# Layer 1 of the tower computed unit-major in four blocks of 128, so the transpose of its result, with its copy and timeline step, goes away

A Trainium2 kernel in raw Bass, reviewed for correctness before it was run.

## The reference

~~~python
import numpy as np
import jax
import jax.numpy as jnp
def _softmax(x, axis=-1):
    return jax.nn.softmax(x, axis=axis)
def _gelu(x):
    return jax.nn.gelu(x, approximate=True)
def _silu(x):
    return jax.nn.silu(x)
def _sigmoid(x):
    return jax.nn.sigmoid(x)
def _layernorm(x, axis=-1, eps=1e-05):
    m = jnp.mean(x, axis=axis, keepdims=True)
    v = jnp.var(x, axis=axis, keepdims=True)
    return (x - m) / jnp.sqrt(v + eps)
def _scatter_add(tgt, idx, src, axis=0):
    return tgt.at[idx].add(src)
def _segment_sum(src, seg, n):
    return jax.ops.segment_sum(src, seg, n)
kernel_name = 'mk_dlrm_tower_d1_rec_r8_766735'
def setup_inputs(seed: int=0):
    np.random.seed(seed)
    _w = jnp.asarray
    def _rec_inputs():
        import jax
        import jax.numpy as jnp
        _tk = jax.random.key(seed)
        ids = jnp.stack([jax.random.randint(jax.random.fold_in(_tk, 200 + f), (512,), 0, v, jnp.int32) for f, v in enumerate([12500, 125000, 1250, 12500, 1000, 1000, 1000, 12500, 12500, 1250, 12500, 1250, 1000, 1250, 1250, 1250, 1000, 12500, 1250, 12500, 12500, 1250, 1250, 1000, 1250, 1250])], axis=1)
        tbl_0 = 0.05 * jax.random.normal(jax.random.fold_in(_tk, 500 + 0), (12500, 128), jnp.float32)
        tbl_1 = 0.05 * jax.random.normal(jax.random.fold_in(_tk, 500 + 1), (125000, 128), jnp.float32)
        tbl_2 = 0.05 * jax.random.normal(jax.random.fold_in(_tk, 500 + 2), (1250, 128), jnp.float32)
        tbl_3 = 0.05 * jax.random.normal(jax.random.fold_in(_tk, 500 + 3), (12500, 128), jnp.float32)
        tbl_4 = 0.05 * jax.random.normal(jax.random.fold_in(_tk, 500 + 4), (1000, 128), jnp.float32)
        tbl_5 = 0.05 * jax.random.normal(jax.random.fold_in(_tk, 500 + 5), (1000, 128), jnp.float32)
        tbl_6 = 0.05 * jax.random.normal(jax.random.fold_in(_tk, 500 + 6), (1000, 128), jnp.float32)
        tbl_7 = 0.05 * jax.random.normal(jax.random.fold_in(_tk, 500 + 7), (12500, 128), jnp.float32)
        tbl_8 = 0.05 * jax.random.normal(jax.random.fold_in(_tk, 500 + 8), (12500, 128), jnp.float32)
        tbl_9 = 0.05 * jax.random.normal(jax.random.fold_in(_tk, 500 + 9), (1250, 128), jnp.float32)
        tbl_10 = 0.05 * jax.random.normal(jax.random.fold_in(_tk, 500 + 10), (12500, 128), jnp.float32)
        tbl_11 = 0.05 * jax.random.normal(jax.random.fold_in(_tk, 500 + 11), (1250, 128), jnp.float32)
        tbl_12 = 0.05 * jax.random.normal(jax.random.fold_in(_tk, 500 + 12), (1000, 128), jnp.float32)
        tbl_13 = 0.05 * jax.random.normal(jax.random.fold_in(_tk, 500 + 13), (1250, 128), jnp.float32)
        tbl_14 = 0.05 * jax.random.normal(jax.random.fold_in(_tk, 500 + 14), (1250, 128), jnp.float32)
        tbl_15 = 0.05 * jax.random.normal(jax.random.fold_in(_tk, 500 + 15), (1250, 128), jnp.float32)
        tbl_16 = 0.05 * jax.random.normal(jax.random.fold_in(_tk, 500 + 16), (1000, 128), jnp.float32)
        tbl_17 = 0.05 * jax.random.normal(jax.random.fold_in(_tk, 500 + 17), (12500, 128), jnp.float32)
        tbl_18 = 0.05 * jax.random.normal(jax.random.fold_in(_tk, 500 + 18), (1250, 128), jnp.float32)
        tbl_19 = 0.05 * jax.random.normal(jax.random.fold_in(_tk, 500 + 19), (12500, 128), jnp.float32)
        tbl_20 = 0.05 * jax.random.normal(jax.random.fold_in(_tk, 500 + 20), (12500, 128), jnp.float32)
        tbl_21 = 0.05 * jax.random.normal(jax.random.fold_in(_tk, 500 + 21), (1250, 128), jnp.float32)
        tbl_22 = 0.05 * jax.random.normal(jax.random.fold_in(_tk, 500 + 22), (1250, 128), jnp.float32)
        tbl_23 = 0.05 * jax.random.normal(jax.random.fold_in(_tk, 500 + 23), (1000, 128), jnp.float32)
        tbl_24 = 0.05 * jax.random.normal(jax.random.fold_in(_tk, 500 + 24), (1250, 128), jnp.float32)
        tbl_25 = 0.05 * jax.random.normal(jax.random.fold_in(_tk, 500 + 25), (1250, 128), jnp.float32)
        _rk = jax.random.fold_in(_tk, 7)
        r_dense = -0.000520686 + 1.00062 * jax.random.normal(jax.random.fold_in(_rk, 101), (512, 128), jnp.float32)
        W_top1 = 0.0456912 * jax.random.normal(jax.random.fold_in(_tk, 801), (479, 512), jnp.float32)
        W_top2 = 0.0441942 * jax.random.normal(jax.random.fold_in(_tk, 802), (512, 256), jnp.float32)
        W_top3 = 0.0625 * jax.random.normal(jax.random.fold_in(_tk, 803), (256, 1), jnp.float32)
        b_top1 = jnp.zeros((512,), jnp.float32)
        b_top2 = jnp.zeros((256,), jnp.float32)
        return (r_dense, ids, tbl_0, tbl_1, tbl_2, tbl_3, tbl_4, tbl_5, tbl_6, tbl_7, tbl_8, tbl_9, tbl_10, tbl_11, tbl_12, tbl_13, tbl_14, tbl_15, tbl_16, tbl_17, tbl_18, tbl_19, tbl_20, tbl_21, tbl_22, tbl_23, tbl_24, tbl_25, W_top1, b_top1, W_top2, b_top2, W_top3)
    r_dense, ids, tbl_0, tbl_1, tbl_2, tbl_3, tbl_4, tbl_5, tbl_6, tbl_7, tbl_8, tbl_9, tbl_10, tbl_11, tbl_12, tbl_13, tbl_14, tbl_15, tbl_16, tbl_17, tbl_18, tbl_19, tbl_20, tbl_21, tbl_22, tbl_23, tbl_24, tbl_25, W_top1, b_top1, W_top2, b_top2, W_top3 = _rec_inputs()
    def _L0_rec_setup():
        import jax, jax.numpy as jnp
        import numpy as np
        B, NUM_EMBS, D = (2048, 26, 128)
        key = jax.random.key(seed)
        k1, k2 = jax.random.split(key)
        dense = jax.random.normal(k1, (B, D), dtype=jnp.float32)
        embs = jax.random.normal(k2, (B, NUM_EMBS, D), dtype=jnp.float32)
        return {'dense': dense, 'embs': embs}
    _L0_rec_all = _L0_rec_setup()
    _L0_rec_in = {k: v for k, v in _L0_rec_all.items() if k in ()}
    del _L0_rec_all
    return {'r_dense': r_dense, 'ids': ids, 'tbl_0': tbl_0, 'tbl_1': tbl_1, 'tbl_2': tbl_2, 'tbl_3': tbl_3, 'tbl_4': tbl_4, 'tbl_5': tbl_5, 'tbl_6': tbl_6, 'tbl_7': tbl_7, 'tbl_8': tbl_8, 'tbl_9': tbl_9, 'tbl_10': tbl_10, 'tbl_11': tbl_11, 'tbl_12': tbl_12, 'tbl_13': tbl_13, 'tbl_14': tbl_14, 'tbl_15': tbl_15, 'tbl_16': tbl_16, 'tbl_17': tbl_17, 'tbl_18': tbl_18, 'tbl_19': tbl_19, 'tbl_20': tbl_20, 'tbl_21': tbl_21, 'tbl_22': tbl_22, 'tbl_23': tbl_23, 'tbl_24': tbl_24, 'tbl_25': tbl_25, 'W_top1': W_top1, 'b_top1': b_top1, 'W_top2': W_top2, 'b_top2': b_top2, 'W_top3': W_top3}
def reference(r_dense, ids, tbl_0, tbl_1, tbl_2, tbl_3, tbl_4, tbl_5, tbl_6, tbl_7, tbl_8, tbl_9, tbl_10, tbl_11, tbl_12, tbl_13, tbl_14, tbl_15, tbl_16, tbl_17, tbl_18, tbl_19, tbl_20, tbl_21, tbl_22, tbl_23, tbl_24, tbl_25, W_top1, b_top1, W_top2, b_top2, W_top3):
    import jax
    import jax.numpy as jnp
    def _L0_rec_ref(dense, embs):
        import jax, jax.numpy as jnp
        import numpy as np
        B, NUM_EMBS, D = (2048, 26, 128)
        T = jnp.concatenate([dense[:, None, :], embs], axis=1)
        N = T.shape[1]
        Z = jnp.einsum('bnd,bmd->bnm', T, T)
        iu0, iu1 = jnp.triu_indices(N, k=1)
        return Z[:, iu0, iu1]
    e = jnp.stack([tbl_0[ids[:, 0]], tbl_1[ids[:, 1]], tbl_2[ids[:, 2]], tbl_3[ids[:, 3]], tbl_4[ids[:, 4]], tbl_5[ids[:, 5]], tbl_6[ids[:, 6]], tbl_7[ids[:, 7]], tbl_8[ids[:, 8]], tbl_9[ids[:, 9]], tbl_10[ids[:, 10]], tbl_11[ids[:, 11]], tbl_12[ids[:, 12]], tbl_13[ids[:, 13]], tbl_14[ids[:, 14]], tbl_15[ids[:, 15]], tbl_16[ids[:, 16]], tbl_17[ids[:, 17]], tbl_18[ids[:, 18]], tbl_19[ids[:, 19]], tbl_20[ids[:, 20]], tbl_21[ids[:, 21]], tbl_22[ids[:, 22]], tbl_23[ids[:, 23]], tbl_24[ids[:, 24]], tbl_25[ids[:, 25]]], axis=1)
    z = _L0_rec_ref(r_dense, e)
    z = z.reshape(z.shape[0], -1)
    h = jnp.concatenate([z, r_dense], axis=1)
    h = jnp.maximum(h @ W_top1 + b_top1, 0.0)
    h = jnp.maximum(h @ W_top2 + b_top2, 0.0)
    y = h @ W_top3
    return y
_drawn_inputs = setup_inputs
def setup_inputs(seed=0):
    import zlib
    import numpy as np
    out = dict(_drawn_inputs(seed))
    spreads = {'b_top1': (0.0, 0.1), 'b_top2': (0.0, 0.1)}
    factors = {}
    for name, (base, spread) in spreads.items():
        noise = np.random.default_rng([zlib.crc32(name.encode()), seed]).standard_normal(out[name].shape)
        drawn = base * np.exp(spread * noise) if base else spread * noise
        out[name] = jnp.asarray(drawn.astype(out[name].dtype))
    for name, factor in factors.items():
        out[name] = (out[name] * factor).astype(out[name].dtype)
    return out
~~~

## The kernel before

This version passed the check below.

~~~python
from contextlib import ExitStack
import concourse.bass as bass
from concourse import mybir
P = 128
BATCH = 512
TILES = BATCH // P
D = 128
SIZES = [12500, 125000, 1250, 12500, 1000, 1000, 1000, 12500, 12500, 1250, 12500, 1250, 1000, 1250, 1250, 1250, 1000,
         12500, 1250, 12500, 12500, 1250, 1250, 1000, 1250, 1250]
FIELDS = len(SIZES)
PLACES = FIELDS + 1
PAD = 32
SAMPLES = 4
H1 = 512
H2 = 256
ONEHOT = [4, 5, 6, 12, 16, 23]
K_OH = len(ONEHOT)
OH_ROWS = 125
OH_CHUNKS = [SIZES[f] // OH_ROWS for f in ONEHOT]
KINDS = sorted(set(OH_CHUNKS))
MOST = max(OH_CHUNKS)
TABLES = 3
HEAD = 2
PARTS = 3
HOTS = 8
ACT_EVERY = 4
MERGED = 3
GATHERED = [f for f in range(FIELDS) if f not in ONEHOT]
PLACE_FIELDS = ONEHOT + GATHERED
FIRST = 1 + K_OH
ROW_TILES = 2
GROUPS = [(a, min(4, PLACES - a)) for a in range(FIRST, PLACES, 4)]
CHUNKS = 4
LOW = FIELDS - 4 * CHUNKS
SHARED = 3
LOW_AT = 4 * SHARED + LOW
LOW_DMAS = 4
BIAS_AT = P - 1
HALVES = 4
QH = P // SAMPLES // HALVES
ACT_SAMPLES = 2
WARM_UP = 24
def timeline():
    steps = [("dense", 0, 0)]
    for i in range(K_OH):
        steps.append(("onehot", 0, i))
        if i >= K_OH - MERGED:
            steps.append(("rows", 0, i - (K_OH - MERGED)))
    steps += [("rows", 0, g) for g in range(MERGED, len(GROUPS))]
    for t in range(1, TILES):
        steps += [("gram", t - 1, 0), ("gram", t - 1, 1), ("rows", t, 0), ("gram", t - 1, 2), ("gram", t - 1, 3)]
        if t >= 2:
            steps += [("turn", t - 2, 0), ("rows", t, 1), ("rows", t, 2), ("layer2", t - 2, 0)]
        else:
            steps += [("rows", t, 1), ("rows", t, 2)]
        steps += [("rows", t, 3), ("layer1", t - 1, 0)]
        steps += [("rows", t, g) for g in range(4, len(GROUPS))]
        steps += [("layer1", t - 1, 1)]
    t = TILES - 1
    steps += [("gram", t, 0), ("gram", t, 1), ("turn", t - 1, 0), ("gram", t, 2), ("gram", t, 3)]
    steps += [("layer2", t - 1, 0), ("layer1", t, 0), ("layer1", t, 1), ("turn", t, 0), ("layer2", t, 0)]
    return steps
STEPS = timeline()
def banks_filled(step):
    return sum(kind in ("dense", "onehot", "rows", "turn") for kind, _, _ in STEPS[:STEPS.index(step) + 1])
def transposes(step):
    return sum(kind in ("dense", "rows", "turn") for kind, _, _ in STEPS[:STEPS.index(step) + 1])
def first_hot(i):
    return sum(OH_CHUNKS[:i])
def split_parts(i, c):
    return 1 if i == 0 and c < HEAD else i + 2
def by_scalar(k):
    return k % ACT_EVERY == ACT_EVERY - 1
def hots_made(k, scalar):
    return sum(by_scalar(x) == scalar for x in range(k + 1))
def dlrm_tower(nc, dense, ids, ids_oh, tbls, w1, w2, b2, w3, out):
    f32, f32r, i32 = mybir.dt.float32, mybir.dt.float32r, mybir.dt.int32
    ALU, ACT = mybir.AluOpType, mybir.ActivationFunctionType
    with ExitStack() as ctx:
        def sb(name, shape, dt=f32):
            return ctx.enter_context(nc.sbuf_tensor(name, shape, dt))
        def pb(name, shape):
            return ctx.enter_context(nc.psum_tensor(name, shape, f32))
        def sem(name):
            return ctx.enter_context(nc.semaphore(name))
        idx = sb("idx", [P, TILES, FIELDS], i32)
        dense_sb = sb("dense_sb", [P, TILES, D])
        rows = sb("rows", [P, ROW_TILES, len(GATHERED), D])
        XT = sb("XT", [P, BATCH, PAD])
        Zt = sb("Zt", [P, CHUNKS, BATCH])
        Zlow = sb("Zlow", [LOW, 2, LOW, P])
        w1_sb = sb("w1_sb", [P, CHUNKS + 1, H1])
        w2_sb = sb("w2_sb", [P, H1 // P, H2])
        b2_sb = sb("b2_sb", [P, H2])
        w3_sb = sb("w3_sb", [P, H2])
        ident = sb("ident", [P, P])
        h1 = sb("h1", [P, H1])
        h1T = sb("h1T", [P, H1 // P, P])
        h2 = sb("h2", [P, H2])
        h2w = sb("h2w", [P, H2])
        y = sb("y", [P, TILES])
        ids_bc = sb("ids_bc", [OH_ROWS, TABLES, BATCH], i32)
        rownum_i = sb("rownum_i", [OH_ROWS, len(KINDS), MOST], i32)
        rownum = sb("rownum", [OH_ROWS, len(KINDS), MOST])
        minus_row = sb("minus_row", [OH_ROWS, len(KINDS), MOST])
        table = sb("table", [OH_ROWS, TABLES, MOST * D])
        t_hi = sb("t_hi", [OH_ROWS, PARTS, MOST * D], f32r)
        t_lo = sb("t_lo", [OH_ROWS, PARTS, MOST * D], f32r)
        hot = sb("hot", [OH_ROWS, HOTS, BATCH], f32r)
        apart = sb("apart", [OH_ROWS, 2, BATCH])
        tp = pb("tp", [P, 2, BATCH])
        gr = pb("gr", [P, 2, QH, SAMPLES, PAD])
        l1 = pb("l1", [P, H1])
        l2 = pb("l2", [P, 2 * H2])
        idx_in, dense_in, w1_in, w2_in = sem("idx_in"), sem("dense_in"), sem("w1_in"), sem("w2_in")
        ids_in = [sem(f"ids_in{i}") for i in range(K_OH)]
        table_in = [sem(f"table_in{i}") for i in range(K_OH)]
        rows_in = [[sem(f"rows_in{t}_{g}") for g in range(len(GROUPS))] for t in range(TILES)]
        low_in = [sem(f"low_in{t}") for t in range(TILES)]
        y_out = sem("y_out")
        ident_zero, ident_ready, xt_ready, zt_ready = (
            sem("ident_zero"), sem("ident_ready"), sem("xt_ready"), sem("zt_ready"))
        iota_ready, rownum_ready = sem("iota_ready"), sem("rownum_ready")
        hi_ready, lo_ready, apart_ready = sem("hi_ready"), sem("lo_ready"), sem("apart_ready")
        hot_dve, hot_act, hot_used = sem("hot_dve"), sem("hot_act"), sem("hot_used")
        tp_full, tp_empty = sem("tp_full"), sem("tp_empty")
        gram_full, gram_dve, gram_act = sem("gram_full"), sem("gram_dve"), sem("gram_act")
        l1_full, h1_ready, l2_full = sem("l1_full"), sem("h1_ready"), sem("l2_full")
        h2_sum, y_ready = sem("h2_sum"), sem("y_ready")
        block = ctx.enter_context(nc.Block())
        @block.sync
        def _(sp):
            sp.dma_start(idx[:], ids.rearrange("(t p) f -> p t f", p=P)).then_inc(idx_in, 16)
            for i, f in enumerate(ONEHOT):
                n = OH_CHUNKS[i]
                if i >= TABLES:
                    sp.wait_ge(lo_ready, split_parts(i - TABLES, MOST))
                sp.dma_start(table[:, i % TABLES, 0:n * D],
                             tbls[f].rearrange("(p c) d -> p (c d)", c=n)).then_inc(table_in[i], 16)
                if i >= TABLES:
                    sp.wait_ge(hot_used, first_hot(i - TABLES + 1))
                sp.dma_start(ids_bc[:, i % TABLES, :],
                             ids_oh[i:i + 1, :].broadcast_to((OH_ROWS, BATCH))).then_inc(ids_in[i], 16)
                if i == 0:
                    sp.dma_start(dense_sb[:], dense.rearrange("(t p) d -> p t d", p=P)).then_inc(dense_in, 16)
            sp.dma_start(w1_sb[:], w1).then_inc(w1_in, 16)
            sp.dma_start(w2_sb[:], w2.rearrange("(j p) k -> p j k", p=P)).then_inc(w2_in, 16)
            sp.dma_start(b2_sb[:], b2.rearrange("(o k) -> o k", o=1).broadcast_to((P, H2))).then_inc(w2_in, 16)
            sp.dma_start(w3_sb[:], w3.rearrange("k o -> o k").broadcast_to((P, H2))).then_inc(w2_in, 16)
            def low_stars(t):
                sp.wait_ge(gram_dve, HALVES * (t + 1))
                sp.wait_ge(gram_act, HALVES * (t + 1))
                tile = slice(t * P, (t + 1) * P)
                for g in range(LOW_DMAS):
                    sp.dma_start(Zt[32 * g + LOW_AT:32 * g + LOW_AT + LOW, 0:-(-(LOW - g) // 4), tile],
                                 Zlow[:, t % 2, g:LOW:4, :]).then_inc(low_in[t], 16)
            def result(t):
                sp.wait_ge(y_ready, t + 1)
                with nc.allow_non_contiguous_dma(reason="one value per sample"):
                    sp.dma_start(out[t * P:(t + 1) * P, :], y[:, t:t + 1]).then_inc(y_out, 16)
            for t in range(TILES):
                low_stars(t)
                if t:
                    result(t - 1)
            result(TILES - 1)
            sp.wait_ge(y_out, 16 * TILES)
        @block.gpsimd
        def _(pool):
            nc.gpsimd.memset(ident[:], 0.0).then_inc(ident_zero, 1)
            for v, n in enumerate(KINDS):
                nc.gpsimd.iota(rownum_i[:, v, :], pattern=[[1, MOST]], base=0,
                               channel_multiplier=n).then_inc(iota_ready, 1)
            pool.wait_ge(ident_zero, 1)
            nc.gpsimd.affine_select(out=ident[:], in_=ident[:], compare_op=ALU.not_equal, fill=1.0, base=0,
                                    pattern=[[-1, P]], channel_multiplier=1).then_inc(ident_ready, 1)
            pool.wait_ge(idx_in, 16)
            for t in range(TILES):
                for g, (a, n) in enumerate(GROUPS):
                    if t >= ROW_TILES:
                        pool.wait_ge(tp_full, transposes(("rows", t - ROW_TILES, g)))
                    for place in range(a, a + n):
                        f = PLACE_FIELDS[place - 1]
                        nc.gpsimd.indirect_dma_start(
                            rows[:, t % ROW_TILES, place - FIRST, :], None, tbls[f],
                            bass.IndirectOffsetOnAxis(ap=idx[:, t, f:f + 1], axis=0)).then_inc(rows_in[t][g], 16)
        @block.tensor
        def _(pe):
            banks, halves = 0, 0
            pe.wait_ge(ident_ready, 1)
            for _ in range(WARM_UP):
                nc.tensor.transpose(l2[:, 0:P], ident[:], ident[:])
            for kind, t, i in STEPS:
                tile = slice(t * P, (t + 1) * P)
                bank = banks % 2
                if kind in ("dense", "rows", "onehot", "turn"):
                    if banks >= 2:
                        pe.wait_ge(tp_empty, banks - 1)
                    banks += 1
                if kind == "dense":
                    pe.wait_ge(dense_in, 16)
                    for j in range(TILES):
                        last = nc.tensor.transpose(tp[:, bank, j * P:(j + 1) * P], dense_sb[:, j, :], ident[:])
                    last.then_inc(tp_full, 1)
                elif kind == "rows":
                    a, n = GROUPS[i]
                    pe.wait_ge(rows_in[t][i], 16 * n)
                    for j in range(n):
                        last = nc.tensor.transpose(tp[:, bank, j * P:(j + 1) * P],
                                                   rows[:, t % ROW_TILES, a + j - FIRST, :], ident[:])
                    last.then_inc(tp_full, 1)
                elif kind == "onehot":
                    n = OH_CHUNKS[i]
                    for c in range(n):
                        k = first_hot(i) + c
                        pe.wait_ge(hi_ready, split_parts(i, c))
                        pe.wait_ge(lo_ready, split_parts(i, c))
                        pe.wait_ge(hot_act if by_scalar(k) else hot_dve, hots_made(k, by_scalar(k)))
                        nc.tensor.matmul(tp[:, bank, :], t_hi[:, i % PARTS, c * D:(c + 1) * D], hot[:, k % HOTS, :],
                                         start=c == 0, stop=False)
                        nc.tensor.matmul(tp[:, bank, :], t_lo[:, i % PARTS, c * D:(c + 1) * D], hot[:, k % HOTS, :],
                                         start=False, stop=c == n - 1).then_inc(hot_used, 1)
                elif kind == "gram":
                    pe.wait_ge(tp_empty, banks_filled(("rows", t, len(GROUPS) - 1)))
                    if halves == 0:
                        pe.wait_ge(xt_ready, 1)
                    if halves >= 2:
                        pe.wait_ge(gram_dve, halves - 1)
                        pe.wait_ge(gram_act, halves - 1)
                    for q in range(QH):
                        b = t * P + SAMPLES * (i * QH + q)
                        last = nc.tensor.matmul(gr[:, halves % 2, q, :, 0:FIELDS],
                                                XT[:, b:b + SAMPLES, :].rearrange("d s n -> d (s n)"),
                                                XT[:, b:b + SAMPLES, 1:PLACES], start=True, stop=True)
                    last.then_inc(gram_full, 1)
                    halves += 1
                elif kind == "layer1" and i == 0:
                    if t == 0:
                        pe.wait_ge(w1_in, 16)
                    else:
                        pe.wait_ge(h1_ready, t)
                    nc.tensor.matmul(l1[:], XT[:, tile, 0], w1_sb[:, CHUNKS, :], start=True, stop=False)
                    pe.wait_ge(gram_dve, halves)
                    pe.wait_ge(gram_act, halves)
                    for c in range(SHARED, CHUNKS):
                        nc.tensor.matmul(l1[:], Zt[:, c, tile], w1_sb[:, c, :], start=False, stop=False)
                elif kind == "layer1":
                    pe.wait_ge(low_in[t], 16 * LOW_DMAS)
                    for c in range(SHARED):
                        last = nc.tensor.matmul(l1[:], Zt[:, c, tile], w1_sb[:, c, :], start=False,
                                                stop=c == SHARED - 1)
                    last.then_inc(l1_full, 1)
                elif kind == "turn":
                    pe.wait_ge(h1_ready, t + 1)
                    for j in range(H1 // P):
                        last = nc.tensor.transpose(tp[:, bank, j * P:(j + 1) * P], h1[:, j * P:(j + 1) * P],
                                                   ident[:])
                    last.then_inc(tp_full, 1)
                elif kind == "layer2":
                    if t == 0:
                        pe.wait_ge(w2_in, 3 * 16)
                    else:
                        pe.wait_ge(h2_sum, t)
                    pe.wait_ge(tp_empty, banks_filled(("turn", t, 0)))
                    for j in range(H1 // P):
                        last = nc.tensor.matmul(l2[:, 0:H2], h1T[:, j, :], w2_sb[:, j, :], start=j == 0,
                                                stop=j == H1 // P - 1)
                    last.then_inc(l2_full, 1)
        def copy_gram(copy, t, h, half, samples):
            for s in samples:
                first = h * QH * SAMPLES + s
                end = first + (QH - 1) * SAMPLES + 1
                for g in range(4):
                    copy(Zt[32 * g:32 * g + PLACES, :, t * P + first:t * P + end:SAMPLES].rearrange("n c q -> n q c"),
                         gr[32 * s:32 * s + PLACES, half, :, s, LOW + g:FIELDS:4])
                last = copy(Zlow[:, t % 2, :, first:end:SAMPLES].rearrange("n m q -> n q m"),
                            gr[32 * s:32 * s + LOW, half, :, s, 0:LOW])
            return last
        @block.scalar
        def _(act):
            banks, halves = 0, 0
            def high_part(i, c0, c1):
                act.wait_ge(table_in[i], 16)
                if i >= PARTS:
                    act.wait_ge(hot_used, first_hot(i - PARTS + 1))
                nc.scalar.copy(t_hi[:, i % PARTS, c0 * D:c1 * D],
                               table[:, i % TABLES, c0 * D:c1 * D]).then_inc(hi_ready, 1)
            def one_hot(i, k):
                made, c = hots_made(k, True), k - first_hot(i)
                act.wait_ge(ids_in[i], 16)
                act.wait_ge(rownum_ready, 2)
                if made > 2:
                    act.wait_ge(hot_act, made - 2)
                nc.scalar.activation(apart[:, made % 2, :], ids_bc[:, i % TABLES, :], ACT.Abs,
                                     bias=minus_row[:, KINDS.index(OH_CHUNKS[i]), c:c + 1]).then_inc(apart_ready, 1)
                act.wait_ge(apart_ready, made)
                if k >= HOTS:
                    act.wait_ge(hot_used, k - HOTS + 1)
                nc.scalar.activation(hot[:, k % HOTS, :], apart[:, made % 2, :], ACT.Relu, bias=1.0,
                                     scale=-1.0).then_inc(hot_act, 1)
            mine = [[k for k in range(first_hot(i), first_hot(i + 1)) if by_scalar(k)] for i in range(K_OH)]
            high_part(0, 0, HEAD)
            high_part(0, HEAD, OH_CHUNKS[0])
            one_hot(0, mine[0][0])
            high_part(1, 0, OH_CHUNKS[1])
            for kind, t, i in STEPS:
                if kind == "onehot":
                    for k in mine[i][1:]:
                        one_hot(i, k)
                    if i + 2 < K_OH:
                        high_part(i + 2, 0, OH_CHUNKS[i + 2])
                    if i + 1 < K_OH:
                        one_hot(i + 1, mine[i + 1][0])
                    act.wait_ge(hot_used, first_hot(i + 1))
                    nc.scalar.copy(XT[:, :, 1 + i], tp[:, banks % 2, :]).then_inc(tp_empty, 1)
                    banks += 1
                elif kind == "gram":
                    if halves == 0:
                        act.wait_ge(zt_ready, 1)
                    if i == 0 and t >= 2:
                        act.wait_ge(low_in[t - 2], 16 * LOW_DMAS)
                    act.wait_ge(gram_full, halves + 1)
                    copy_gram(nc.scalar.copy, t, i, halves % 2,
                              range(SAMPLES - ACT_SAMPLES, SAMPLES)).then_inc(gram_act, 1)
                    halves += 1
                elif kind in ("dense", "rows", "turn"):
                    act.wait_ge(tp_full, transposes((kind, t, i)))
                    if kind == "dense":
                        nc.scalar.copy(XT[:, :, 0], tp[:, banks % 2, :]).then_inc(tp_empty, 1)
                    elif kind == "rows":
                        a, n = GROUPS[i]
                        nc.scalar.copy(
                            XT[:, t * P:(t + 1) * P, a:a + n],
                            tp[:, banks % 2, 0:n * P].rearrange("p (n b) -> p b n", n=n)).then_inc(tp_empty, 1)
                    else:
                        nc.scalar.copy(h1T[:].rearrange("p j b -> p (j b)"), tp[:, banks % 2, :]).then_inc(tp_empty, 1)
                    banks += 1
        @block.vector
        def _(dve):
            halves = 0
            nc.vector.memset(Zt[:], 1.0).then_inc(zt_ready, 1)
            dve.wait_ge(iota_ready, len(KINDS))
            nc.vector.tensor_copy(rownum[:], rownum_i[:]).then_inc(rownum_ready, 1)
            nc.vector.tensor_scalar(minus_row[:], rownum_i[:], -1.0, None, ALU.mult).then_inc(rownum_ready, 1)
            dve.wait_ge(rownum_ready, 2)
            def low_part(i, c0, c1):
                dve.wait_ge(hi_ready, split_parts(i, c0))
                if i >= PARTS:
                    dve.wait_ge(hot_used, first_hot(i - PARTS + 1))
                nc.vector.tensor_tensor(t_lo[:, i % PARTS, c0 * D:c1 * D], table[:, i % TABLES, c0 * D:c1 * D],
                                        t_hi[:, i % PARTS, c0 * D:c1 * D].bitcast(f32),
                                        ALU.subtract).then_inc(lo_ready, 1)
            for kind, t, i in STEPS:
                if kind == "onehot":
                    dve.wait_ge(ids_in[i], 16)
                    for c in range(OH_CHUNKS[i]):
                        if i == 0 and c in (1, HEAD + 1):
                            low_part(0, *((0, HEAD) if c == 1 else (HEAD, OH_CHUNKS[0])))
                        if i + 1 < K_OH and c == OH_CHUNKS[i] // 2 + 1:
                            low_part(i + 1, 0, OH_CHUNKS[i + 1])
                        k = first_hot(i) + c
                        if not by_scalar(k):
                            if k >= HOTS:
                                dve.wait_ge(hot_used, k - HOTS + 1)
                            nc.vector.tensor_scalar(hot[:, k % HOTS, :], ids_bc[:, i % TABLES, :],
                                                    rownum[:, KINDS.index(OH_CHUNKS[i]), c:c + 1], None,
                                                    ALU.is_equal).then_inc(hot_dve, 1)
                    if i == K_OH - 1:
                        nc.vector.memset(XT[:, :, PLACES:PAD], 0.0).then_inc(xt_ready, 1)
                elif kind == "gram":
                    if halves == 0:
                        dve.wait_ge(zt_ready, 1)
                    if i == 0 and t >= 2:
                        dve.wait_ge(low_in[t - 2], 16 * LOW_DMAS)
                    dve.wait_ge(gram_full, halves + 1)
                    copy_gram(nc.vector.tensor_copy, t, i, halves % 2,
                              range(SAMPLES - ACT_SAMPLES)).then_inc(gram_dve, 1)
                    halves += 1
                elif kind == "layer1" and i == 1:
                    dve.wait_ge(l1_full, t + 1)
                    if t:
                        dve.wait_ge(l2_full, t)
                    nc.vector.tensor_scalar(h1[:], l1[:], 0.0, None, ALU.max).then_inc(h1_ready, 1)
                elif kind == "layer2":
                    dve.wait_ge(l2_full, t + 1)
                    if t == 0:
                        dve.wait_ge(w2_in, 3 * 16)
                    else:
                        dve.wait_ge(y_ready, t)
                    nc.vector.tensor_tensor(h2[:], l2[:, 0:H2], b2_sb[:], ALU.add).then_inc(h2_sum, 1)
                    dve.wait_ge(h2_sum, t + 1)
                    nc.vector.scalar_tensor_tensor(out=h2w[:], in0=h2[:], scalar=0.0, in1=w3_sb[:], op0=ALU.max,
                                                   op1=ALU.mult, accum_out=y[:, t:t + 1]).then_inc(y_ready, 1)
def kernel(**inputs):
    import numpy as np
    import concourse.bacc as bacc
    from concourse import mybir as mb
    from concourse.bass_utils import run_bass_kernel_spmd as run
    nc = bacc.Bacc("TRN2", target_bir_lowering=False, num_devices=1)
    place_of = {0: 0, **{f + 1: 1 + i for i, f in enumerate(PLACE_FIELDS)}}
    top1 = np.asarray(inputs["W_top1"])
    w1 = np.zeros((P, CHUNKS + 1, H1), top1.dtype)
    pairs = [sorted((place_of[n], place_of[m])) for n in range(PLACES) for m in range(n + 1, PLACES)]
    for row, (n, m) in enumerate(pairs):
        if m > LOW:
            c, g = divmod(m - LOW - 1, 4)
            w1[32 * g + n, c] = top1[row]
        else:
            c, g = divmod(m - 1, 4)
            w1[32 * g + LOW_AT + n, c] = top1[row]
    w1[BIAS_AT, CHUNKS - 1] = np.asarray(inputs["b_top1"])
    w1[:, CHUNKS] = top1[len(pairs):]
    ids = np.asarray(inputs["ids"])
    arrays = {"dense": inputs["r_dense"], "ids": ids, "ids_oh": ids[:, ONEHOT].T, "w1": w1, "w2": inputs["W_top2"],
              "b2": inputs["b_top2"], "w3": inputs["W_top3"]}
    arrays.update({f"tbl_{f}": inputs[f"tbl_{f}"] for f in range(FIELDS)})
    arrays = {n: np.ascontiguousarray(a) for n, a in arrays.items()}
    aps = {n: nc.dram_tensor(n, a.shape, mb.dt.from_np(a.dtype), kind="ExternalInput").ap() for n, a in arrays.items()}
    out = nc.dram_tensor("y_out_dram", (BATCH, 1), mb.dt.float32, kind="ExternalOutput").ap()
    dlrm_tower(nc, aps["dense"], aps["ids"], aps["ids_oh"], [aps[f"tbl_{f}"] for f in range(FIELDS)], aps["w1"],
               aps["w2"], aps["b2"], aps["w3"], out)
    r = run(nc, [arrays], core_ids=[0])
    return r.results[0]["y_out_dram"]
~~~

## The change

Layer 1 now swaps its operands, with the weight block as the stationary operand and the samples streaming, so each block of 128 hidden units comes out with units on partitions and can feed layer 2 as it is. That removes the "turn" step: four transposes, a ScalarE copy and one trip through the `tp` banks per tile. The ReLU and layer 2 go block by block, so VectorE and layer 2 can follow close behind the matmuls. In the last tile the four blocks use the four banks of `gr`, which is idle by then, so the part that does not depend on the low-star DMAs can run ahead for all blocks.

~~~diff
--- before.py
+++ after.py
@@ -34,8 +34,9 @@
 LOW = FIELDS - 4 * CHUNKS
 SHARED = 3
 LOW_AT = 4 * SHARED + LOW
 LOW_DMAS = 4
+BLOCKS = H1 // P
 BIAS_AT = P - 1
 HALVES = 4
 QH = P // SAMPLES // HALVES
 ACT_SAMPLES = 2
@@ -48,24 +49,22 @@
             steps.append(("rows", 0, i - (K_OH - MERGED)))
     steps += [("rows", 0, g) for g in range(MERGED, len(GROUPS))]
     for t in range(1, TILES):
         steps += [("gram", t - 1, 0), ("gram", t - 1, 1), ("rows", t, 0), ("gram", t - 1, 2), ("gram", t - 1, 3)]
+        steps += [("rows", t, 1), ("rows", t, 2)]
         if t >= 2:
-            steps += [("turn", t - 2, 0), ("rows", t, 1), ("rows", t, 2), ("layer2", t - 2, 0)]
-        else:
-            steps += [("rows", t, 1), ("rows", t, 2)]
-        steps += [("rows", t, 3), ("layer1", t - 1, 0)]
-        steps += [("rows", t, g) for g in range(4, len(GROUPS))]
-        steps += [("layer1", t - 1, 1)]
+            steps += [("layer2", t - 2, 0)]
+        steps += [("rows", t, g) for g in range(3, len(GROUPS))]
+        steps += [("layer1", t - 1, 0), ("layer1", t - 1, 1)]
     t = TILES - 1
-    steps += [("gram", t, 0), ("gram", t, 1), ("turn", t - 1, 0), ("gram", t, 2), ("gram", t, 3)]
-    steps += [("layer2", t - 1, 0), ("layer1", t, 0), ("layer1", t, 1), ("turn", t, 0), ("layer2", t, 0)]
+    steps += [("gram", t, h) for h in range(HALVES)]
+    steps += [("layer2", t - 1, 0), ("layer1", t, 0), ("layer1", t, 1), ("layer2", t, 0)]
     return steps
 STEPS = timeline()
 def banks_filled(step):
-    return sum(kind in ("dense", "onehot", "rows", "turn") for kind, _, _ in STEPS[:STEPS.index(step) + 1])
+    return sum(kind in ("dense", "onehot", "rows") for kind, _, _ in STEPS[:STEPS.index(step) + 1])
 def transposes(step):
-    return sum(kind in ("dense", "rows", "turn") for kind, _, _ in STEPS[:STEPS.index(step) + 1])
+    return sum(kind in ("dense", "rows") for kind, _, _ in STEPS[:STEPS.index(step) + 1])
 def first_hot(i):
     return sum(OH_CHUNKS[:i])
 def split_parts(i, c):
     return 1 if i == 0 and c < HEAD else i + 2
@@ -89,14 +88,13 @@
         XT = sb("XT", [P, BATCH, PAD])
         Zt = sb("Zt", [P, CHUNKS, BATCH])
         Zlow = sb("Zlow", [LOW, 2, LOW, P])
         w1_sb = sb("w1_sb", [P, CHUNKS + 1, H1])
-        w2_sb = sb("w2_sb", [P, H1 // P, H2])
+        w2_sb = sb("w2_sb", [P, BLOCKS, H2])
         b2_sb = sb("b2_sb", [P, H2])
         w3_sb = sb("w3_sb", [P, H2])
         ident = sb("ident", [P, P])
-        h1 = sb("h1", [P, H1])
-        h1T = sb("h1T", [P, H1 // P, P])
+        h1 = sb("h1", [P, BLOCKS, P])
         h2 = sb("h2", [P, H2])
         h2w = sb("h2w", [P, H2])
         y = sb("y", [P, TILES])
         ids_bc = sb("ids_bc", [OH_ROWS, TABLES, BATCH], i32)
@@ -109,9 +107,9 @@
         hot = sb("hot", [OH_ROWS, HOTS, BATCH], f32r)
         apart = sb("apart", [OH_ROWS, 2, BATCH])
         tp = pb("tp", [P, 2, BATCH])
         gr = pb("gr", [P, 2, QH, SAMPLES, PAD])
-        l1 = pb("l1", [P, H1])
+        l1 = pb("l1", [P, BLOCKS, P])
         l2 = pb("l2", [P, 2 * H2])
         idx_in, dense_in, w1_in, w2_in = sem("idx_in"), sem("dense_in"), sem("w1_in"), sem("w2_in")
         ids_in = [sem(f"ids_in{i}") for i in range(K_OH)]
         table_in = [sem(f"table_in{i}") for i in range(K_OH)]
@@ -126,8 +124,12 @@
         tp_full, tp_empty = sem("tp_full"), sem("tp_empty")
         gram_full, gram_dve, gram_act = sem("gram_full"), sem("gram_dve"), sem("gram_act")
         l1_full, h1_ready, l2_full = sem("l1_full"), sem("h1_ready"), sem("l2_full")
         h2_sum, y_ready = sem("h2_sum"), sem("y_ready")
+        def l1_block(t, u):
+            if t < TILES - 1:
+                return l1[:, u, :]
+            return gr[:].rearrange("p h q s n -> p (h q s n)")[:, u * 2 * H2:u * 2 * H2 + P]
         block = ctx.enter_context(nc.Block())
         @block.sync
         def _(sp):
             sp.dma_start(idx[:], ids.rearrange("(t p) f -> p t f", p=P)).then_inc(idx_in, 16)
@@ -185,15 +187,20 @@
                             bass.IndirectOffsetOnAxis(ap=idx[:, t, f:f + 1], axis=0)).then_inc(rows_in[t][g], 16)
         @block.tensor
         def _(pe):
             banks, halves = 0, 0
+            def early_part(t, u):
+                units, tile = slice(u * P, (u + 1) * P), slice(t * P, (t + 1) * P)
+                nc.tensor.matmul(l1_block(t, u), w1_sb[:, CHUNKS, units], XT[:, tile, 0], start=True, stop=False)
+                for c in range(SHARED, CHUNKS):
+                    nc.tensor.matmul(l1_block(t, u), w1_sb[:, c, units], Zt[:, c, tile], start=False, stop=False)
             pe.wait_ge(ident_ready, 1)
             for _ in range(WARM_UP):
                 nc.tensor.transpose(l2[:, 0:P], ident[:], ident[:])
             for kind, t, i in STEPS:
                 tile = slice(t * P, (t + 1) * P)
                 bank = banks % 2
-                if kind in ("dense", "rows", "onehot", "turn"):
+                if kind in ("dense", "rows", "onehot"):
                     if banks >= 2:
                         pe.wait_ge(tp_empty, banks - 1)
                     banks += 1
                 if kind == "dense":
@@ -235,36 +242,33 @@
                     halves += 1
                 elif kind == "layer1" and i == 0:
                     if t == 0:
                         pe.wait_ge(w1_in, 16)
-                    else:
-                        pe.wait_ge(h1_ready, t)
-                    nc.tensor.matmul(l1[:], XT[:, tile, 0], w1_sb[:, CHUNKS, :], start=True, stop=False)
+                    elif t < TILES - 1:
+                        pe.wait_ge(h1_ready, BLOCKS * t)
                     pe.wait_ge(gram_dve, halves)
                     pe.wait_ge(gram_act, halves)
-                    for c in range(SHARED, CHUNKS):
-                        nc.tensor.matmul(l1[:], Zt[:, c, tile], w1_sb[:, c, :], start=False, stop=False)
+                    if t == TILES - 1:
+                        for u in range(BLOCKS):
+                            early_part(t, u)
                 elif kind == "layer1":
                     pe.wait_ge(low_in[t], 16 * LOW_DMAS)
-                    for c in range(SHARED):
-                        last = nc.tensor.matmul(l1[:], Zt[:, c, tile], w1_sb[:, c, :], start=False,
-                                                stop=c == SHARED - 1)
-                    last.then_inc(l1_full, 1)
-                elif kind == "turn":
-                    pe.wait_ge(h1_ready, t + 1)
-                    for j in range(H1 // P):
-                        last = nc.tensor.transpose(tp[:, bank, j * P:(j + 1) * P], h1[:, j * P:(j + 1) * P],
-                                                   ident[:])
-                    last.then_inc(tp_full, 1)
+                    for u in range(BLOCKS):
+                        if t < TILES - 1:
+                            early_part(t, u)
+                        for c in range(SHARED):
+                            last = nc.tensor.matmul(l1_block(t, u), w1_sb[:, c, u * P:(u + 1) * P], Zt[:, c, tile],
+                                                    start=False, stop=c == SHARED - 1)
+                        last.then_inc(l1_full, 1)
                 elif kind == "layer2":
                     if t == 0:
                         pe.wait_ge(w2_in, 3 * 16)
                     else:
                         pe.wait_ge(h2_sum, t)
-                    pe.wait_ge(tp_empty, banks_filled(("turn", t, 0)))
-                    for j in range(H1 // P):
-                        last = nc.tensor.matmul(l2[:, 0:H2], h1T[:, j, :], w2_sb[:, j, :], start=j == 0,
-                                                stop=j == H1 // P - 1)
+                    for u in range(BLOCKS):
+                        pe.wait_ge(h1_ready, BLOCKS * t + u + 1)
+                        last = nc.tensor.matmul(l2[:, 0:H2], h1[:, u, :], w2_sb[:, u, :], start=u == 0,
+                                                stop=u == BLOCKS - 1)
                     last.then_inc(l2_full, 1)
         def copy_gram(copy, t, h, half, samples):
             for s in samples:
                 first = h * QH * SAMPLES + s
@@ -321,19 +325,17 @@
                     act.wait_ge(gram_full, halves + 1)
                     copy_gram(nc.scalar.copy, t, i, halves % 2,
                               range(SAMPLES - ACT_SAMPLES, SAMPLES)).then_inc(gram_act, 1)
                     halves += 1
-                elif kind in ("dense", "rows", "turn"):
+                elif kind in ("dense", "rows"):
                     act.wait_ge(tp_full, transposes((kind, t, i)))
                     if kind == "dense":
                         nc.scalar.copy(XT[:, :, 0], tp[:, banks % 2, :]).then_inc(tp_empty, 1)
-                    elif kind == "rows":
+                    else:
                         a, n = GROUPS[i]
                         nc.scalar.copy(
                             XT[:, t * P:(t + 1) * P, a:a + n],
                             tp[:, banks % 2, 0:n * P].rearrange("p (n b) -> p b n", n=n)).then_inc(tp_empty, 1)
-                    else:
-                        nc.scalar.copy(h1T[:].rearrange("p j b -> p (j b)"), tp[:, banks % 2, :]).then_inc(tp_empty, 1)
                     banks += 1
         @block.vector
         def _(dve):
             halves = 0
@@ -375,12 +377,13 @@
                     copy_gram(nc.vector.tensor_copy, t, i, halves % 2,
                               range(SAMPLES - ACT_SAMPLES)).then_inc(gram_dve, 1)
                     halves += 1
                 elif kind == "layer1" and i == 1:
-                    dve.wait_ge(l1_full, t + 1)
                     if t:
                         dve.wait_ge(l2_full, t)
-                    nc.vector.tensor_scalar(h1[:], l1[:], 0.0, None, ALU.max).then_inc(h1_ready, 1)
+                    for u in range(BLOCKS):
+                        dve.wait_ge(l1_full, BLOCKS * t + u + 1)
+                        nc.vector.tensor_scalar(h1[:, u, :], l1_block(t, u), 0.0, None, ALU.max).then_inc(h1_ready, 1)
                 elif kind == "layer2":
                     dve.wait_ge(l2_full, t + 1)
                     if t == 0:
                         dve.wait_ge(w2_in, 3 * 16)
~~~

## The check

The check is the build for the chip, then a run in the instruction-level simulator with its race detector on. The run must end, and the outputs must be finite and agree with the reference within bounds. The ways it can end:

A. it passes
B. a data race: two accesses to the same memory (SBUF, PSUM or DRAM) that nothing orders, a PSUM bank conflict among them
C. a semaphore race: a wait that different increments can meet, or an increment or clear that is not ordered with a wait and can change what the wait sees
D. deadlock or hang: instructions wait on each other for ever, whether the build finds the cycle, the simulator stops, or the run times out
E. NaN or inf turns up in an output or on the way
F. wrong values: finite, but they differ from the reference by more than the check allows
G. a read of memory that was never written or still holds another tile's data, or an access out of bounds
H. the build refuses the kernel: no space, an operand or instruction that the hardware rules do not allow, or a check of the builder such as low-precision accumulation
I. the chip stops the program with an error

## The review, before the run

**Layout: safe.** `matmul(l1_block(t, u), w1_sb[:, c, units], Zt[:, c, tile])` gives [unit, sample]. `h1[:, u, :]` as stationary against `w2_sb[:, u, :]` contracts over unit `u*128+p`, which matches the load `"(j p) k -> p j k"`. The bias row survives. Partition 127 of chunk 3 keeps the memset 1.0, because gram copies end at partition 122 and low-star DMAs reach only chunks 0 to 2.

**`tp` counts: safe.** "turn" is gone from PE, ScalarE, `banks_filled` and `transposes` alike, so bank parity and thresholds still agree.

**`h1` reuse: safe.** VectorE waits `l2_full, t` before it overwrites, and layer 2 of t-1 precedes layer 1 of t on PE. Layer 2 waits `BLOCKS * t + u + 1` on `h1_ready`, which VectorE alone raises, four per tile.

**`l2`: safe.** PE waits `h2_sum, t` before it rewrites the bank.

**`l1` between tiles: safe.** `pe.wait_ge(h1_ready, BLOCKS * t)` covers all four reads of the previous tile. At t=3 the wait is skipped, but `l1` is not used there.

**Last tile in `gr`: safe.** The stride `u * 2 * H2` is 512 fp32, one bank per block, so four accumulation groups can stay open together. PE waits `gram_dve` and `gram_act` at 16, so every gram copy has finished. VectorE reads bank u while PE writes bank u+1.

**Deadlock: none found.** PE and VectorE both run layer1(0), layer2(0), layer1(1), layer2(1), and so on. SP issues `low_stars(2)` before `result(1)` and `low_stars(3)` before `result(2)`, so layer 1 never waits on a result that depends on it.

**Build and space.** PSUM is 2+4+1+1 = 8 banks. Layer 1's operand shapes are 128x128, and the `gr` rearrange merges contiguous dimensions.

**Accumulation inside `l1`.** For t < 3 each block's group ends before the next `start=True`. That flag clears bits over the bank but not data, so finished blocks keep their values. The gram matmuls already rely on this.

**Least trusted: the single bank of `l1` for t = 0, 1, 2.** `l1 = pb("l1", [P, BLOCKS, P])` is 4 x 128 x 4 = 2048 bytes, so all four blocks share one bank on all partitions. PE raises `l1_full` after each block and goes straight into `early_part(t, u + 1)` and three more matmuls, writing the same bank.

VectorE passes `dve.wait_ge(l1_full, BLOCKS * t + u + 1)` and reads `l1_block(t, u)` at that moment. Inside the block loop PE waits on nothing from VectorE. The only wait that orders VectorE's reads before PE's writes is `h1_ready, BLOCKS * t`, taken once per tile.

So at t=0 the read of block 0, released at `l1_full` = 1, is unordered with the five matmuls of block 1. The same holds for blocks 1 and 2, and again at t=1 and t=2. The overlap is real: VectorE has finished its gram copies and is normally parked on the semaphore.

The bytes are disjoint. However, the Trainium skill's PSUM page says a TensorE write and a VectorE read of one bank and 32-partition quadrant collide even at disjoint columns, so they must be ordered by bank.

The old code was clean here: one `l1_full` after the whole bank, one read, then `h1_ready`. Elsewhere `tp` and `gr` alternate banks, and the two gram readers use different quadrants. The repair is to let VectorE wait for `BLOCKS * (t + 1)` when t < 3, or to spread the blocks over banks.

The remaining doubt is whether the detector judges PSUM by bank or only by bytes. By bytes, nothing else found here would fail.

Chances: A 0.22, B 0.70, C 0.01, D 0.02, E 0.01, F 0.02, G 0.01, H 0.01, I 0.00

Forecast: B

## The result

The version failed with a data race.

~~~text
PsumBankConflict: PSUM bank conflict (core 0): DVE READ(l1) and the earlier PE WRITE(l1) both use PSUM bank 6, partitions 0-31, and nothing orders them: the earlier instruction is PE instruction #210 and engine DVE is only synchronized with PE instructions through #201. Two engines may not access one 2048-byte PSUM bank within the same 32-partition quadrant at the same time, reads included and whether or not their bytes overlap (here partitions 0-127 on PE and 0-127 on DVE): the bank is one single-ported RAM per partition and the hardware does not arbitrate. On trn2 the NEFF runs to completion and NRT reports TRAINIUM_NC_ERROR_TYPE_PSUM_COLLISION (NRT_EXEC_COMPLETED_WITH_ERR, code 1004), a colliding read can return corrupted data and a colliding Activation or DVE write is mostly dropped; measured for every pairing of a PE write, an Activation read or write and a DVE read or write in one block, clean across quadrants and across banks. Order the two with a semaphore wait, or put them on different banks. (neuron-cc's scheduler fences such pairs, in a pass concourse does not run; Tile serializes the accesses to each PSUM bank.)
Prior Instruction I-763 :  PE Matmult out=[dt.float32@l1_set+256:[[512, 128], [1, 128]]] in=[dt.float32@Zt_set+512:[[2048, 128], [1, 128]], dt.float32@w1_sb_set+768:[[2560, 128], [1, 128]]] start_tensor_calc=False stop_tensor_calc=False tile_size=(128, 128) tile_position=(0, 0) 
Current Instruction I-1544 : DVE TensorScalarPtr wait:S[l1_full]>=1 out=[dt.float32@h1_set:[[512, 128], [1, 128]]] in=[dt.float32@l1_set:[[512, 128], [1, 128]], 0] op0=AluOpType.max reverse0=False op1=AluOpType.bypass reverse1=False apply_transpose=False is_tensor_scalar_addr=False is_scalar_tensor_tensor=False is_tensor_tensor_scan=False negate_second_output=False  update:S[h1_ready]++1
~~~

## The repair

A later version passed the same check. Against the failing version:

~~~diff
--- before.py
+++ after.py
@@ -68,6 +68,8 @@
     return sum(OH_CHUNKS[:i])
 def split_parts(i, c):
     return 1 if i == 0 and c < HEAD else i + 2
+def units_ready(t, u):
+    return t + 1 + (u if t == TILES - 1 else 0)
 def by_scalar(k):
     return k % ACT_EVERY == ACT_EVERY - 1
 def hots_made(k, scalar):
@@ -244,7 +246,7 @@
                     if t == 0:
                         pe.wait_ge(w1_in, 16)
                     elif t < TILES - 1:
-                        pe.wait_ge(h1_ready, BLOCKS * t)
+                        pe.wait_ge(h1_ready, t)
                     pe.wait_ge(gram_dve, halves)
                     pe.wait_ge(gram_act, halves)
                     if t == TILES - 1:
@@ -258,14 +260,15 @@
                         for c in range(SHARED):
                             last = nc.tensor.matmul(l1_block(t, u), w1_sb[:, c, u * P:(u + 1) * P], Zt[:, c, tile],
                                                     start=False, stop=c == SHARED - 1)
-                        last.then_inc(l1_full, 1)
+                        if t == TILES - 1 or u == BLOCKS - 1:
+                            last.then_inc(l1_full, 1)
                 elif kind == "layer2":
                     if t == 0:
                         pe.wait_ge(w2_in, 3 * 16)
                     else:
                         pe.wait_ge(h2_sum, t)
                     for u in range(BLOCKS):
-                        pe.wait_ge(h1_ready, BLOCKS * t + u + 1)
+                        pe.wait_ge(h1_ready, units_ready(t, u))
                         last = nc.tensor.matmul(l2[:, 0:H2], h1[:, u, :], w2_sb[:, u, :], start=u == 0,
                                                 stop=u == BLOCKS - 1)
                     last.then_inc(l2_full, 1)
@@ -380,9 +383,14 @@
                 elif kind == "layer1" and i == 1:
                     if t:
                         dve.wait_ge(l2_full, t)
-                    for u in range(BLOCKS):
-                        dve.wait_ge(l1_full, BLOCKS * t + u + 1)
-                        nc.vector.tensor_scalar(h1[:, u, :], l1_block(t, u), 0.0, None, ALU.max).then_inc(h1_ready, 1)
+                    if t < TILES - 1:
+                        dve.wait_ge(l1_full, t + 1)
+                        nc.vector.tensor_scalar(h1[:], l1[:], 0.0, None, ALU.max).then_inc(h1_ready, 1)
+                    else:
+                        for u in range(BLOCKS):
+                            dve.wait_ge(l1_full, units_ready(t, u))
+                            nc.vector.tensor_scalar(h1[:, u, :], l1_block(t, u), 0.0, None,
+                                                    ALU.max).then_inc(h1_ready, 1)
                 elif kind == "layer2":
                     dve.wait_ge(l2_full, t + 1)
                     if t == 0:
~~~

## Which parts matter

Each of these was run through the same check:

- only the part of the repair at lines 261 to 261 (from `last.then_inc(l1_full, 1)`) of the failing version: deadlocked ("DeadlockException: Deadlock detected! / simulate(): machine quiescent with 29 timeline(s) still parked — deadlock: /   core 0 I-1272: parked on SemWait { wait: SyncWait { sync_type: semaphore, id: 155, ant_name: Some("gram_full"), wait_mode: sem_ge_imm, wait_value: Some(7), wait_reg: None }, receive_overhead_ns: 8 }")
- the repair without its part at lines 247 to 247 (from `pe.wait_ge(h1_ready, BLOCKS * t)`) of the failing version: deadlocked ("DeadlockException: Deadlock detected! / simulate(): machine quiescent with 18 timeline(s) still parked — deadlock: /   core 0 I-1303: parked on SemWait { wait: SyncWait { sync_type: semaphore, id: 155, ant_name: Some("gram_full"), wait_mode: sem_ge_imm, wait_value: Some(9), wait_reg: None }, receive_overhead_ns: 8 }")
- the repair without its part at lines 261 to 261 (from `last.then_inc(l1_full, 1)`) of the failing version: read memory that it had not written, or went out of bounds ("RuntimeError: Attempt to read data for psum tensor l1 (id: 3) accessed memory that's partially uninitialized")
- the repair without its part at lines 268 to 268 (from `pe.wait_ge(h1_ready, BLOCKS * t + u + 1)`) of the failing version: deadlocked ("DeadlockException: Deadlock detected! / simulate(): machine quiescent with 19 timeline(s) still parked — deadlock: /   core 0 I-1298: parked on SemWait { wait: SyncWait { sync_type: semaphore, id: 153, ant_name: Some("tp_full"), wait_mode: sem_ge_imm, wait_value: Some(15), wait_reg: None }, receive_overhead_ns: 8 }")
- the repair without its part at lines 383 to 385 (from `for u in range(BLOCKS):`) of the failing version: deadlocked ("DeadlockException: Deadlock detected! / simulate(): machine quiescent with 29 timeline(s) still parked — deadlock: /   core 0 I-1272: parked on SemWait { wait: SyncWait { sync_type: semaphore, id: 155, ant_name: Some("gram_full"), wait_mode: sem_ge_imm, wait_value: Some(7), wait_reg: None }, receive_overhead_ns: 8 }")
- only the part of the repair at lines 71 to 71 (from `def by_scalar(k):`) of the failing version: failed with a data race, as before

## Why

For tiles 0 to 2, `l1_block` returns `l1[:, u, :]`. `l1` is 4 x 128 fp32, or 2048 bytes per partition, so the four blocks are different columns of one PSUM bank on all 128 partitions.

PE raises `l1_full` after each block and goes straight on to the next. Inside `for u in range(BLOCKS):` it waits for nothing. VectorE waits `dve.wait_ge(l1_full, BLOCKS * t + u + 1)` and reads block u at once. The waits in the other direction, `pe.wait_ge(h1_ready, BLOCKS * t)` among them, all stand outside that loop.

The message can be counted out. Each block is five matmuls: dense and c=3 in `early_part`, then c = 0, 1, 2. The VectorE read has `wait:S[l1_full]>=1` and input `l1_set` at offset 0, so it is block 0 of tile 0. That wait covers PE through block 0's last matmul, #201. Block 1 is then #202 to #206, and block 2 starts at #207, which makes #210 its c=1 matmul.

The printed offsets agree: `l1_set+256` is u=2, `w1_sb_set+768` is c=1 and u=2, `Zt_set+512` is c=1 and tile 0. Nothing holds PE out of block 2 while VectorE reads block 0. The bytes are disjoint, but bank 6 is shared.

The repair orders the two for t < 3. The guard `if t == TILES - 1 or u == BLOCKS - 1` raises `l1_full` once, after the last block. VectorE waits `dve.wait_ge(l1_full, t + 1)` and reads the whole bank. PE waits `pe.wait_ge(h1_ready, t)` before the next tile writes it. This is a cure: write, read and rewrite are ordered by semaphores. The last tile stays block by block because its blocks lie in four banks of `gr`.

The guard and the VectorE branch belong together.

- **Guard alone (line 261), or the repair without lines 383 to 385: deadlock.** VectorE reads block 0, then waits in `layer1` of tile 0 for `l1_full` 2. Its `gram` copies of tile 1 come later in its code. On PE, the third `gram` of tile 1 comes before `layer1` of tile 1, which would give that second increment, and it waits `gram_dve` 5. So VectorE waits for PE and PE for VectorE. The parked wait for `gram_full` 7 fits ScalarE behind them.
- **Repair without line 261:** `l1_full` reaches 1 after block 0, and VectorE may read all of `l1` before the later blocks are written, hence "partially uninitialized".

Lines 247 and 268 do not remove the race; they keep the counts in step.

- **Without 247:** `h1_ready` is 1 after tile 0. In PE's code `layer1` of tile 1 first waits for 4 and only later raises the `l1_full` that VectorE needs to add to `h1_ready`. So PE waits for VectorE and VectorE for PE.
- **Without 268:** PE's `layer2` of tile 0 waits for `h1_ready` 2 at u=1. VectorE gives that increment only after `layer1` of tile 1, which PE issues later.

`units_ready` by itself changes nothing, as its run shows.

A smaller repair keeps the four increments and lets VectorE wait for `BLOCKS * (t + 1)` when t < 3 (not run). The failing run stopped at tile 0; the same lines run for tiles 1 and 2, but no conflict there was shown.

## On a chip

Yes, wherever the read and the writes overlap in time. The Trainium skill's PSUM page gives, for a TensorE write against a VectorE read of one bank and quadrant even at disjoint columns, error 1004, and says that colliding readers mostly get wrong data, which here could put wrong values into `h1`. How often they would overlap on a chip is not shown, but nothing in the code keeps them apart.

## The review in hindsight

The review was right on cause and letter. The deciding step was to size the tile, "4 x 128 x 4 = 2048 bytes, so all four blocks share one bank on all partitions", and then to look for a wait from VectorE back to PE inside the block loop and find none. It also separated the last tile, where the 512-element stride gives each block its own bank; the repair keeps that path block by block.

Two small flaws. It called `h1_ready, BLOCKS * t` the only wait that orders VectorE's reads before PE's writes, but PE's `layer2` of the tile before also waits on `h1_ready` ahead of the next `layer1`. And it named only "the five matmuls of block 1" as unordered with the read of block 0. No wait stops PE after block 1 either, so that read is unordered with blocks 2 and 3 as well, and the message names a matmul of block 2. Its suggested VectorE wait, `BLOCKS * (t + 1)`, differs from the repair shown and was not run.

## What to carry to other kernels

When one matmul result is split into pieces so that its reader can start early, work out which PSUM bank each piece lies in. The Trainium skill's PSUM page orders engines by bank and 32-partition quadrant, so disjoint columns of one bank and quadrant need a semaphore both ways; in separate banks each bank still needs its own reads and writes ordered. When the number of increments per tile changes, renumber every wait on that semaphore and on those that follow it: four partial repairs with mismatched counts deadlocked, and one read unwritten memory.
